# Rescheduling of the per-image statistics chain across Pool, PE, ACT and DVE, with triple-buffered beta and slope

A Trainium2 kernel in raw Bass, reviewed for correctness before it was run.

## The reference

~~~python
import numpy as np
import jax
import jax.numpy as jnp
def _softmax(x, axis=-1):
    return jax.nn.softmax(x, axis=axis)
def _gelu(x):
    return jax.nn.gelu(x, approximate=True)
def _silu(x):
    return jax.nn.silu(x)
def _sigmoid(x):
    return jax.nn.sigmoid(x)
def _layernorm(x, axis=-1, eps=1e-05):
    m = jnp.mean(x, axis=axis, keepdims=True)
    v = jnp.var(x, axis=axis, keepdims=True)
    return (x - m) / jnp.sqrt(v + eps)
def _scatter_add(tgt, idx, src, axis=0):
    return tgt.at[idx].add(src)
def _segment_sum(src, seg, n):
    return jax.ops.segment_sum(src, seg, n)
kernel_name = 'mk_conv_preact_d1_conv_nchw64_r2_b7154a'
def setup_inputs(seed: int=0):
    np.random.seed(seed)
    _w = jnp.asarray
    def _rec_inputs():
        import jax
        import jax.numpy as jnp
        _gk = jax.random.key(seed)
        x = -7.109e-05 + 0.9999 * jax.random.normal(jax.random.fold_in(_gk, 1), (16, 32, 128, 128), jnp.float32)
        return x
    x = _rec_inputs()
    def _L0_conv_setup():
        import jax, jax.numpy as jnp
        from jax import lax
        import numpy as np
        B, C, H, W = (16, 32, 128, 128)
        K = 3
        PAD = (K - 1) // 2
        key = jax.random.key(seed)
        ks = jax.random.split(key, 5)
        x = jax.random.normal(ks[0], (B, C, H, W), dtype=jnp.float32)
        w1 = jax.random.normal(ks[1], (C * K * K, C), dtype=jnp.float32) * 0.1
        b1 = jax.random.normal(ks[2], (C * K * K,), dtype=jnp.float32) * 0.1
        fscale = jax.random.normal(ks[3], (C,), dtype=jnp.float32) * 0.1
        conv_bias = jax.random.normal(ks[4], (C,), dtype=jnp.float32) * 0.1
        return {'x': x, 'w1': w1, 'b1': b1, 'fscale': fscale, 'conv_bias': conv_bias}
    _L0_conv_all = _L0_conv_setup()
    _L0_conv_in = {k: v for k, v in _L0_conv_all.items() if k in ('w1', 'b1', 'fscale', 'conv_bias')}
    del _L0_conv_all
    return {'x': x, 'L0_conv_w1': _L0_conv_in['w1'], 'L0_conv_b1': _L0_conv_in['b1'], 'L0_conv_fscale': _L0_conv_in['fscale'], 'L0_conv_conv_bias': _L0_conv_in['conv_bias']}
def reference(x, L0_conv_w1, L0_conv_b1, L0_conv_fscale, L0_conv_conv_bias):
    import jax
    import jax.numpy as jnp
    def _L0_conv_ref(x, w1, b1, fscale, conv_bias):
        import jax, jax.numpy as jnp
        from jax import lax
        import numpy as np
        B, C, H, W = (16, 32, 128, 128)
        K = 3
        PAD = (K - 1) // 2
        b, c, h, w = x.shape
        avg = x.mean(axis=(2, 3))
        dyn = avg @ w1.T + b1
        wk = jax.nn.sigmoid(dyn).reshape(b * c, 1, K, K)
        xf = x.reshape(1, b * c, h, w)
        y = lax.conv_general_dilated(xf, wk, window_strides=(1, 1), padding=[(PAD, PAD), (PAD, PAD)], feature_group_count=b * c, dimension_numbers=('NCHW', 'OIHW', 'NCHW'))
        y = y.reshape(b, c, h, w) + conv_bias[None, :, None, None]
        fs = fscale[None, :, None, None]
        return (x - y) * fs * x + y
    def _gn(v, G=32, eps=1e-05):
        B_, C_, H_, W_ = v.shape
        g = v.reshape(B_, G, C_ // G, H_, W_)
        m = jnp.mean(g, axis=(2, 3, 4), keepdims=True)
        s = jnp.var(g, axis=(2, 3, 4), keepdims=True)
        return ((g - m) / jnp.sqrt(s + eps)).reshape(v.shape)
    def _ln_c(v, eps=1e-06):
        m = jnp.mean(v, axis=1, keepdims=True)
        s = jnp.var(v, axis=1, keepdims=True)
        return (v - m) / jnp.sqrt(s + eps)
    def _ln_t(v, eps=1e-05):
        m = jnp.mean(v, axis=-1, keepdims=True)
        s = jnp.var(v, axis=-1, keepdims=True)
        return (v - m) / jnp.sqrt(s + eps)
    def _to_tokens(v):
        B_, C_, H_, W_ = v.shape
        return v.reshape(B_, C_, H_ * W_).transpose(0, 2, 1)
    def _from_tokens(t, like):
        B_, C_, H_, W_ = like.shape
        return t.transpose(0, 2, 1).reshape(B_, C_, H_, W_)
    x = x + _L0_conv_ref(_gn(x), L0_conv_w1, L0_conv_b1, L0_conv_fscale, L0_conv_conv_bias)
    return x
_drawn_inputs = setup_inputs
def setup_inputs(seed=0):
    import zlib
    import numpy as np
    out = dict(_drawn_inputs(seed))
    spreads = {}
    factors = {}
    for name, (base, spread) in spreads.items():
        noise = np.random.default_rng([zlib.crc32(name.encode()), seed]).standard_normal(out[name].shape)
        drawn = base * np.exp(spread * noise) if base else spread * noise
        out[name] = jnp.asarray(drawn.astype(out[name].dtype))
    for name, factor in factors.items():
        out[name] = (out[name] * factor).astype(out[name].dtype)
    return out
~~~

## The kernel before

This version passed the check below.

Parts that the change does not touch are left out, as marked.

~~~python
from contextlib import ExitStack
import numpy as np
import concourse.bass as bass
from concourse import mybir
F32 = mybir.dt.float32
ALU = mybir.AluOpType
ACT = mybir.ActivationFunctionType
AX_X = mybir.AxisListType.X
B, C, H, W = 16, 32, 128, 128
TAPS = 3
PARITIES, ROWS, SLOTS = 2, 16, 4
HALF = ROWS * SLOTS
PARTS = PARITIES * HALF
GROUPS = C // SLOTS
STEP = ROWS - 2
BLOCKS = (H - 2) // STEP
COLS = W // PARITIES
STRIDE = COLS + 2
SPAN = BLOCKS * COLS
PAIRED = 7
HALVED = BLOCKS - PAIRED
BANK = 512
BANKS = 2
START = BANK - PAIRED * COLS
END = BANK + HALVED * COLS
LAID = BLOCKS * STRIDE
CONV_TILES = 3
WARM = 176
AHEAD = 6
PIECES = ((0, 1), (1, BLOCKS))
IMAGE = H * W
EPS = 1e-5
TINY = 1e-18
SETS = TAPS * TAPS
MATRICES = GROUPS * TAPS
TRIPLES = HALF // TAPS
XBUFS, OBUFS = 5, 2
LOADS = 2
STORES = 2
FIRST_LOADS = 8
PAIR = 2
PAIRS = GROUPS // PAIR
INPUTS = TAPS * C + TAPS
_AT = {}
_N = 0
for _name, _width in (("average", PARTS), ("band", TAPS * HALF), ("turn", TAPS),
                      ("spread", INPUTS), ("phase", PARTS), ("counts", 1)):
    _AT[_name] = (_N, _N + _width)
    _N += _width
CONST_COLS = _N
def place():
    p = np.arange(PARTS)
    return p // HALF, p % HALF // SLOTS, p % SLOTS
# ... lines 54 to 56 left out
def constants():
# ... lines 58 to 62 left out
    def put(name, value):
        a, b = _AT[name]
        c[:value.shape[0], a:b] = value.reshape(value.shape[0], -1)
    new = np.where(row < ROWS - STEP, COLS, SPAN).astype(np.float32) / np.float32(IMAGE)
    put("average", same * new[:, None])
    put("counts", (row >= ROWS - STEP).astype(np.float32))
# ... lines 69 to 127 left out
def build(nc, x, w1r, gate, const, out):
    with ExitStack() as ctx:
        def sb(name, shape, dt=F32):
            return ctx.enter_context(nc.sbuf_tensor(name, shape, dt))
        def ps(name, shape):
            return ctx.enter_context(nc.psum_tensor(name, shape, F32))
        def sem(name):
            return ctx.enter_context(nc.semaphore(name))
# ... lines 136 to 146 left out
        neg_fcb = sb("neg_fcb", [PARTS, GROUPS])
        inv_neg_f = sb("inv_neg_f", [PARTS, GROUPS])
        warm = sb("warm", [PARTS, 1])
        def const_of(name):
            a, b = _AT[name]
            return cst[:, a:b]
        xs = sb("xs", [PARTS, XBUFS, GROUPS, BLOCKS, STRIDE])
        taps = sb("taps", [PARTS, 2, MATRICES * HALF])
        outs = sb("outs", [PARTS, OBUFS, GROUPS, SPAN])
        linear = sb("linear", [PARTS, GROUPS, SPAN])
        pieces = sb("pieces", [PARTS, 2, GROUPS, len(PIECES), 6])
        row_stats = sb("row_stats", [PARTS, 2, GROUPS, 2])
        shift = sb("shift", [PARTS, 2, 2, GROUPS])
        moments = sb("moments", [PARTS, 2, GROUPS])
        square = sb("square", [PARTS, GROUPS])
        dev_mean = sb("dev_mean", [PARTS, GROUPS])
        factors = sb("factors", [PARTS, 2, GROUPS])
        numbers = sb("numbers", [PARTS, 2, 4, GROUPS])
        VAR, G1, GP, CB = range(4)
        inv_std = sb("inv_std", [PARTS, 2, GROUPS])
        roots = sb("roots", [PARTS, 2, GROUPS])
        beta = sb("beta", [PARTS, 2, GROUPS])
        slope = sb("slope", [PARTS, 2, 2, GROUPS])
        neg_f = factors[:, 0]
        def neg_mean_of(j):
            return shift[:, j % 2, 1]
        avg = sb("avg", [PARTS, GROUPS])
        avg_cols = sb("avg_cols", [PARTS, INPUTS])
        avg_rows = sb("avg_rows", [PARTS, SLOTS * (PARTS + 1)])
        sig = sb("sig", [PARTS, GROUPS * SETS])
        tap = sb("tap", [PARTS, GROUPS, SETS])
        conv_ps = ps("conv_ps", [128, CONV_TILES, BANKS * BANK])
        stat_ps = ps("stat_ps", [128, 512])
        dyn_ps = ps("dyn_ps", [128, 512])
        band_ps = dyn_ps[:, 128:128 + TAPS * HALF]
        mean_ps = stat_ps[:, 0:GROUPS]
        zstats_ps = stat_ps[:, GROUPS:3 * GROUPS]
        avg_ps = stat_ps[0:INPUTS, 128:128 + PARTS]
        sums_ps = dyn_ps[:, 0:GROUPS * SETS]
        first_loaded = [sem(f"first_loaded{k}") for k in range(FIRST_LOADS)]
        x_loaded = [[sem(f"x_loaded{b}_{h}") for h in range(LOADS)] for b in range(XBUFS)]
        outs_free = [sem(f"outs_free{b}") for b in range(OBUFS)]
        gates_loaded = sem("gates_loaded")
# ... lines 190 to 246 left out
        def wait_for_x(eng, i, g):
# ... lines 248 to 250 left out
            else:
                eng.wait_ge(x_loaded[i % XBUFS][g // (GROUPS // LOADS)], 16 * (i // XBUFS + (i % XBUFS > 0)))
        @block.sync
        def _(sp):
            def load(i):
                per = GROUPS // LOADS
                for h in range(LOADS):
                    if i >= XBUFS:
                        sp.wait_ge(product_ready, GROUPS * (i - XBUFS) + per * (h + 1))
                        sp.wait_ge(linear_ready, GROUPS * (i - XBUFS) + per * (h + 1))
                    sp.dma_start(xs[:, i % XBUFS, per * h:per * (h + 1)].rearrange("p g k w -> p (g k w)"),
                                 x[i][:, per * h * LAID:per * (h + 1) * LAID]).then_inc(x_loaded[i % XBUFS][h], 16)
            def load_first():
                per = GROUPS // FIRST_LOADS
# ... lines 265 to 293 left out
        def _(pe):
            TOP, BOTTOM = slice(0, HALF), slice(HALF, PARTS)
            def average(rows, cols):
                return const_of("average")[rows, cols]
            def mean_even(j):
                pe.wait_ge(rows_done, j + 1)
                for cols in (TOP, BOTTOM):
                    nc.tensor.matmul(stat_ps[cols, 0:GROUPS], average(TOP, cols), row_stats[TOP, j % 2, :, 0],
                                     start=True, stop=False).then_inc(mean_half, 1)
            def mean_odd(j):
                pe.wait_ge(mean_half, 2 * j)
                for cols in (TOP, BOTTOM):
                    nc.tensor.matmul(stat_ps[cols, 0:GROUPS], average(BOTTOM, cols), row_stats[BOTTOM, j % 2, :, 0],
                                     start=False, stop=True).then_inc(mean_done, 1)
            def spread_even(j):
                pe.wait_ge(moments_ready, j + 1)
                for cols in (TOP, BOTTOM):
                    nc.tensor.matmul(stat_ps[cols, GROUPS:3 * GROUPS], average(TOP, cols),
                                     moments[TOP].rearrange("p a g -> p (a g)"),
                                     start=True, stop=False).then_inc(zstats_half, 1)
            def spread_odd(j):
                pe.wait_ge(zstats_half, 2 * j)
                for cols in (TOP, BOTTOM):
                    nc.tensor.matmul(stat_ps[cols, GROUPS:3 * GROUPS], average(BOTTOM, cols),
                                     moments[BOTTOM].rearrange("p a g -> p (a g)"),
                                     start=False, stop=True).then_inc(zstats_done, 1)
            def mean_whole(j):
                pe.wait_ge(rows_done, j + 1)
                nc.tensor.matmul(mean_ps, const_of("average"), row_stats[:, j % 2, :, 0],
                                 start=True, stop=True).then_inc(mean_done, 1)
            def spread_whole(j):
                pe.wait_ge(moments_ready, j + 1)
                nc.tensor.matmul(zstats_ps, const_of("average"), moments[:].rearrange("p a g -> p (a g)"),
                                 start=True, stop=True).then_inc(zstats_done, 1)
            def rows_of(rows, s, cols):
                return avg_rows[rows, s * PARTS + cols.start:s * PARTS + cols.stop]
            def averages_whole(j):
                pe.wait_ge(last_columns_set, 1)
                pe.wait_ge(avg_cols_ready, j + 1)
                nc.tensor.matmul(avg_ps, avg_cols[TOP], const_of("phase")[TOP],
                                 start=True, stop=True).then_inc(avg_rows_done, 1)
            def dynamics_whole(j):
                pe.wait_ge(constants_set, 1)
# ... lines 337 to 342 left out
            def averages(j):
                pe.wait_ge(avg_cols_ready, j + 1)
                for outs_of in (slice(0, HALF), slice(HALF, INPUTS)):
                    nc.tensor.matmul(stat_ps[outs_of, 128:128 + PARTS], avg_cols[TOP, outs_of], const_of("phase")[TOP],
                                     start=True, stop=True).then_inc(avg_rows_done, 1)
            def dynamics_first(j):
                at_least(pe, matrices_ready, matrix_steps(j))
                pe.wait_ge(avg_rows_ready, j + 1)
                for s in range(SLOTS):
                    for cols in (TOP, BOTTOM):
                        nc.tensor.matmul(sums_ps[cols], rows_of(TOP, s, cols), w1s[TOP, s],
                                         start=s == 0, stop=False).then_inc(dyn_half, 1)
            def dynamics_second(j):
                rest = slice(HALF, INPUTS)
                pe.wait_ge(dyn_half, 2 * SLOTS * j)
                for s in range(SLOTS):
                    for cols in (TOP, BOTTOM):
                        nc.tensor.matmul(sums_ps[cols], rows_of(rest, s, cols), w1s[rest, s],
                                         start=False, stop=s == SLOTS - 1).then_inc(dyn_done, 1)
            def tile(i, g, half):
                return conv_ps[half, (GROUPS * i + g) % CONV_TILES]
            def paired(i, g, given, taken, k, shift, start, stop):
                at = (TAPS * g + k) * HALF
                return nc.tensor.matmul(tile(i, g, taken)[:, START:BANK], taps[given, i % 2, at:at + HALF],
                                        xs[given, i % XBUFS, g, 0:PAIRED, 1 + shift:1 + shift + COLS],
                                        start=start, stop=stop)
            def halved(i, g, half, k, shift, start, stop):
                at = (TAPS * g + k) * HALF
                return nc.tensor.matmul(tile(i, g, half)[:, BANK:END], taps[half, i % 2, at:at + HALF],
                                        xs[half, i % XBUFS, g, PAIRED:BLOCKS, 1 + shift:1 + shift + COLS],
                                        start=start, stop=stop)
            def across_first(i, g):
                paired(i, g, TOP, BOTTOM, 2, 0, True, False)
                paired(i, g, BOTTOM, TOP, 0, 0, True, False)
            def across_second(i, g):
                paired(i, g, TOP, BOTTOM, 0, 1, False, False).then_inc(to_odd_done, 1)
                paired(i, g, BOTTOM, TOP, 2, -1, False, False).then_inc(to_even_done, 1)
            def own_halves(i, g):
                halved(i, g, TOP, 1, 0, True, False)
                halved(i, g, BOTTOM, 1, 0, True, False)
                halved(i, g, TOP, 2, -1, False, False)
                halved(i, g, BOTTOM, 0, -1, False, False)
                halved(i, g, TOP, 0, 1, False, True)
                halved(i, g, BOTTOM, 2, 1, False, True)
            def own_parity(i, g):
                n = GROUPS * i + g
                pe.wait_ge(to_even_done, n + 1)
                paired(i, g, TOP, TOP, 1, 0, False, True).then_inc(even_done, 1)
                pe.wait_ge(to_odd_done, n + 1)
                paired(i, g, BOTTOM, BOTTOM, 1, 0, False, True).then_inc(odd_done, 1)
            MEAN = {1: (0, 1), 2: (0, 14), 3: (1, 11)}
            SPREAD = {1: (0, 3), 2: (1, 2), 3: (1, 15)}
            AVERAGES = {1: (0, 9), 2: (1, 6), 3: (2, 4)}
            DYNAMICS = {1: (0, 11), 2: (1, 8), 3: (2, 6)}
            def following(place):
                i, at = place
                return (i + (at + 1) // (2 * GROUPS), (at + 1) % (2 * GROUPS))
            def chain(i, at):
                for j in range(i + 1, min(i + 3, B)):
                    mean = MEAN.get(j, (j - 2, 9))
                    spread = SPREAD.get(j, (j - 2, 13))
                    dynamics = DYNAMICS.get(j, (j - 1, 5))
                    if (i, at) == AVERAGES.get(j, (j - 1, 3)):
                        averages(j)
                    if (i, at) == dynamics:
                        dynamics_first(j)
                    if (i, at) == following(dynamics):
                        dynamics_second(j)
                    if (i, at) == mean:
                        mean_even(j)
                    if (i, at) == following(mean):
                        mean_odd(j)
                    if (i, at) == spread:
                        spread_even(j)
                    if (i, at) == following(spread):
                        spread_odd(j)
            def keep_warm(weights, moving, count):
                for _ in range(count):
                    nc.tensor.matmul(conv_ps[:, CONV_TILES - 1, BANK:BANK + WARM], weights, moving, start=True, stop=True)
            first = xs[:, 0, 0].rearrange("p k w -> p (k w)")
            pe.wait_ge(first_loaded[0], 16)
            for g in range(GROUPS + 1):
# ... lines 425 to 431 left out
            keep_warm(*still, 4)
            pe.wait_ge(r_ready, 1)
            keep_warm(*still, 1)
            averages_whole(0)
# ... lines 436 to 459 left out
        def _(dve):
            def bn(j, g):
                wait_for_x(dve, j, g)
                for k, (a, b) in enumerate(PIECES):
                    ins = nc.vector.bn_stats(pieces[:, j % 2, g, k, :], xs[:, j % XBUFS, g, a:b, 1:1 + COLS])
                ins.then_inc(pieces_done, 1)
            def rows(j):
                dve.wait_ge(counted_ready, j + 1)
                for g in range(GROUPS):
# ... lines 469 to 473 left out
            def whole_triples(j, first, last):
                shape = [PARTS, last - first, TAPS, TRIPLES, TAPS]
                values = tap[:, first:last].rearrange("p g (k q) -> p g k q", q=TAPS)
                nc.vector.tensor_tensor(
                    kept_of(j)[:, first:last, :, 0:TRIPLES * TAPS].rearrange("p g k (a q) -> p g k a q", q=TAPS),
                    bands[:, :, 0:TRIPLES * TAPS].rearrange("p k (a q) -> p k a q", q=TAPS).unsqueeze(1).to_broadcast(shape),
                    values.unsqueeze(3).to_broadcast(shape), ALU.mult).then_inc(matrices_ready, 1)
            def last_column(j):
                values = tap[:].rearrange("p g (k q) -> p g k q", q=TAPS)
                nc.vector.tensor_tensor(
                    kept_of(j)[:, :, :, HALF - 1],
                    bands[:, :, HALF - 1].unsqueeze(1).to_broadcast([PARTS, GROUPS, TAPS]),
                    values[:, :, :, (HALF - 1) % TAPS], ALU.mult).then_inc(matrices_ready, 1)
            def matrices(j):
                dve.wait_ge(tap_ready, j + 1)
# ... lines 489 to 495 left out
            def first_count():
                dve.wait_ge(pieces_done, GROUPS)
                nc.vector.tensor_scalar(pieces[:, 0, :, 1], pieces[:, 0, :, 1], const_of("counts"), None,
                                        ALU.mult).then_inc(counted_ready, 1)
            def first_moments():
                dve.wait_ge(rows_done, 1)
                dve.wait_ge(neg_mean_ready, 1)
                nc.vector.tensor_tensor(moments[:, 0], row_stats[:, 0, :, 0], neg_mean_of(0), ALU.add).then_inc(dev_ready, 1)
                dve.wait_ge(dev_ready, 1)
                nc.vector.tensor_tensor(square[:], moments[:, 0], moments[:, 0], ALU.mult).then_inc(square_ready, 1)
                dve.wait_ge(square_ready, 1)
                nc.vector.tensor_tensor(moments[:, 1], row_stats[:, 0, :, 1], square[:], ALU.add).then_inc(moments_ready, 1)
            def first_averages():
                dve.wait_ge(zstats_copied, 2)
                dve.wait_ge(r_ready, 1)
                nc.vector.tensor_tensor(avg[:], dev_mean[:], inv_std[:, 0], ALU.mult).then_inc(avg_ready, 1)
                dve.wait_ge(avg_ready, 1)
                nc.vector.tensor_tensor(avg_cols[:, 0:TAPS * C].rearrange("p (a g) -> p a g", g=GROUPS),
                                        const_of("spread")[:, 0:TAPS * C].rearrange("p (a g) -> p a g", g=GROUPS),
                                        avg[:].unsqueeze(1).to_broadcast([PARTS, TAPS * SLOTS, GROUPS]),
                                        ALU.mult).then_inc(avg_cols_ready, 1)
            def product(i, g):
                n = GROUPS * i + g
                if g == 0:
                    dve.wait_ge(beta_ready, i + 1)
                    at_least(dve, outs_free[i % OBUFS], 16 * STORES * (i // OBUFS))
                dve.wait_ge(even_done, n + 1)
                dve.wait_ge(odd_done, n + 1)
                nc.vector.scalar_tensor_tensor(
                    out=outs[:, i % OBUFS, g].rearrange("p (k w) -> p k w", w=COLS),
                    in0=xs[:, i % XBUFS, g, :, 1:1 + COLS], scalar=beta[:, i % 2, g:g + 1],
                    in1=conv_ps[:, n % CONV_TILES, START:END].rearrange("p (k w) -> p k w", w=COLS),
                    op0=ALU.add, op1=ALU.mult).then_inc(product_ready, 1)
            def add_last(g):
                dve.wait_ge(product_ready, GROUPS * (B - 1) + g + 1)
                dve.wait_ge(linear_ready, GROUPS * (B - 1) + g + 1)
                tile = outs[:, (B - 1) % OBUFS, g]
                nc.vector.tensor_tensor(tile, tile, linear[:, g], ALU.add).then_inc(last_ready, 1)
            for g in range(GROUPS):
                bn(0, g)
            dve.wait_ge(consts_loaded, 16)
            first_count()
            rows(0)
            nc.vector.tensor_copy(band_ps, const_of("band")).then_inc(constants_set, 1)
            nc.vector.tensor_copy(avg_cols[:, TAPS * C:], const_of("spread")[:, TAPS * C:]).then_inc(last_columns_set, 1)
            first_moments()
            dve.wait_ge(neg_f_ready, 1)
            nc.vector.reciprocal(inv_neg_f[:], neg_f).then_inc(inv_ready, 1)
            for g in range(4):
                bn(1, g)
            first_averages()
            for g in range(4, GROUPS):
                bn(1, g)
            dve.wait_ge(tap_ready, 1)
            last_column(0)
            first_matrices(0, 1)
            rows(1)
            first_matrices(1, PAIRS)
            for g in range(3):
                bn(2, g)
            def bn_ahead(j, first, last):
                if j < B:
                    for g in range(first, last):
                        bn(j, g)
            for i in range(B):
                nxt, stats = i + 1 < B, i + 2 < B
                if i == 0:
                    for g in range(5):
                        product(0, g)
                        bn(2, 3 + g)
                    product(0, 5)
                    rows(2)
                    matrices(1)
                    for g in range(6, GROUPS):
                        bn(3, g - 6)
                        product(0, g)
                    bn(3, 2)
                    bn(3, 3)
                elif i == 1:
                    for g in range(4):
                        product(1, g)
                        bn(3, 4 + g)
                    rows(3)
                    product(1, 4)
                    bn(4, 0)
                    product(1, 5)
                    bn(4, 1)
                    matrices(2)
                    product(1, 6)
                    bn_ahead(4, 2, 4)
                    product(1, 7)
                    bn_ahead(4, 4, AHEAD)
                else:
                    bn_ahead(i + 2, AHEAD, AHEAD + 1)
                    product(i, 0)
                    bn_ahead(i + 2, AHEAD + 1, GROUPS)
                    product(i, 1)
                    bn_ahead(i + 3, 0, 1)
                    if stats:
                        rows(i + 2)
                    product(i, 2)
                    bn_ahead(i + 3, 1, 2)
                    product(i, 3)
                    bn_ahead(i + 3, 2, 3)
                    product(i, 4)
                    if nxt:
                        matrices(i + 1)
# ... lines 603 to 612 left out
        def _(act):
# ... lines 614 to 616 left out
            def negative_mean(j):
                act.wait_ge(mean_done, 2 * j + 1)
                nc.scalar.activation(neg_mean_of(j), mean_ps, ACT.Identity, scale=-1.0).then_inc(neg_mean_ready, 1)
            def fill_margins(j):
                act.wait_ge(neg_mean_ready, j + 1)
# ... lines 622 to 625 left out
                nc.scalar.activation(between, neg_mean_of(j).unsqueeze(2).unsqueeze(3).to_broadcast(
                    [PARTS, GROUPS, PAIRED, 2]), ACT.Identity, scale=-1.0).then_inc(margins_ready, 1)
                nc.scalar.activation(xs[:, j % XBUFS, :, 0:BLOCKS:BLOCKS - 1, 0], neg_mean_of(j).unsqueeze(2).to_broadcast(
                    [PARTS, GROUPS, 2]), ACT.Identity, scale=-1.0).then_inc(margins_ready, 1)
            def centre(j, g):
                act.wait_ge(margins_ready, 2 * (j + 1))
                wait_for_x(act, j, g)
                whole = xs[:, j % XBUFS, g].rearrange("p k w -> p (k w)")
                nc.scalar.activation(whole, whole, ACT.Identity, bias=shift[:, j % 2, 1, g:g + 1]).then_inc(centred_ready, 1)
            def copy_stats(j):
                act.wait_ge(zstats_done, 2 * j + 1)
                nc.scalar.activation(numbers[:, j % 2, VAR], zstats_ps[:, GROUPS:], ACT.Identity,
                                     bias=eps[:, 0:1]).then_inc(zstats_copied, 1)
                nc.scalar.activation(dev_mean[:], zstats_ps[:, 0:GROUPS], ACT.Identity).then_inc(zstats_copied, 1)
            def copy_averages(j):
                act.wait_ge(avg_rows_done, 2 * j + 1)
# ... lines 642 to 650 left out
            def turn_weights():
                act.wait_ge(consts_loaded, 16)
                act.wait_ge(weights_loaded, 16)
                turned = w1s[:].rearrange("p s (g k q) -> p (s g) k q", k=TAPS, q=TAPS)
                for q in range(TAPS):
                    nc.scalar.activation(turned[:, :, 1, q], turned[:, :, 1, q], ACT.Identity,
                                         scale=const_of("turn")[:, q:q + 1]).then_inc(weights_turned, 1)
            def linear_part(i, g):
                n = GROUPS * i + g
                if g == 0:
                    act.wait_ge(gain_ready, i + 1)
                if g % PAIR == 0:
                    at_least(act, out_ready, PAIRS * (i - 1) + g // PAIR + 1)
                act.wait_ge(centred_ready, n + 1)
                nc.scalar.activation(linear[:, g], xs[:, i % XBUFS, g, :, 1:1 + COLS], ACT.Identity,
                                     bias=slope[:, i % 2, 1, g:g + 1], scale=slope[:, i % 2, 0, g:g + 1]).then_inc(linear_ready, 1)
            def count(j):
                act.wait_ge(consts_loaded, 16)
                act.wait_ge(pieces_done, GROUPS * (j + 1))
                nc.scalar.activation(pieces[:, j % 2, :, 1], pieces[:, j % 2, :, 1], ACT.Identity,
                                     scale=const_of("counts")).then_inc(counted_ready, 1)
            turn_weights()
            negative_mean(0)
            fill_margins(0)
            centre(0, 0)
            copy_stats(0)
            for g in range(1, 5):
                centre(0, g)
            copy_averages(0)
            centre(0, 5)
            sigmoid(0)
            centre(0, 6)
            count(1)
            centre(0, 7)
            COPY_STATS = {1: (0, 1), 2: (1, 2)}
            COPY_AVERAGES = {1: (0, 4), 2: (1, 4)}
            COUNT = {2: (0, 6), 3: (1, 5)}
            SIGMOID = {1: (0, 6), 2: (1, 6)}
            MEAN = {1: (0, 0), 2: (1, 0), 3: (1, 7)}
            for i in range(B):
                nxt = i + 1 < B
                for g in range(GROUPS):
                    for j in range(i + 1, min(i + 3, B)):
                        if (i, g) == COPY_STATS.get(j, (j - 1, 0)):
                            copy_stats(j)
                        if (i, g) == COPY_AVERAGES.get(j, (j - 1, 3)):
                            copy_averages(j)
                        if (i, g) == COUNT.get(j, (j - 2, 4)):
                            count(j)
                        if (i, g) == SIGMOID.get(j, (j - 1, 5)):
                            sigmoid(j)
                        if (i, g) == MEAN.get(j, (j - 2, 6)):
                            negative_mean(j)
                            fill_margins(j)
                    linear_part(i, g)
                    if nxt:
                        centre(i + 1, g)
        @block.gpsimd
        def _(pool):
            nc.gpsimd.memset(ones[:], 1.0).then_inc(ones_set, 1)
            nc.gpsimd.memset(minus_half[:], -0.5).then_inc(ones_set, 1)
            nc.gpsimd.memset(eps[:], EPS).then_inc(ones_set, 1)
            nc.gpsimd.memset(shift[:, :, 0], -1.0).then_inc(ones_set, 1)
            nc.gpsimd.memset(avg_rows[:], 0.0).then_inc(rows_cleared, 1)
            pool.wait_ge(gates_loaded, 16)
            nc.gpsimd.tensor_scalar(neg_fs[:], gates[:, 0], -1.0, None, ALU.mult).then_inc(sides_ready, 1)
            nc.gpsimd.tensor_scalar(above[:], gates[:, 0], TINY, None, ALU.is_ge).then_inc(sides_ready, 1)
            nc.gpsimd.tensor_scalar(below[:], gates[:, 0], -TINY, None, ALU.is_le).then_inc(sides_ready, 1)
            pool.wait_ge(sides_ready, 3)
            nc.gpsimd.tensor_tensor(usable[:], above[:], below[:], ALU.add).then_inc(usable_ready, 1)
            pool.wait_ge(usable_ready, 1)
            nc.gpsimd.tensor_tensor(neg_fs[:], neg_fs[:], usable[:], ALU.mult).then_inc(parts_ready, 1)
            nc.gpsimd.tensor_scalar(stand_in[:], usable[:], TINY, -TINY, ALU.mult, ALU.add).then_inc(parts_ready, 1)
            pool.wait_ge(parts_ready, 2)
            nc.gpsimd.tensor_tensor(neg_f, neg_fs[:], stand_in[:], ALU.add).then_inc(neg_f_ready, 1)
            pool.wait_ge(ones_set, 4)
            pool.wait_ge(consts_loaded, 16)
            pool.wait_ge(neg_f_ready, 1)
            def fill_sides():
                nc.gpsimd.tensor_tensor(neg_fcb[:], neg_f, gates[:, 1], ALU.mult).then_inc(factors_ready, 1)
                for k in range(2):
                    nc.gpsimd.tensor_copy(numbers[:, k, CB], gates[:, 1]).then_inc(sides_filled, 1)
                pool.wait_ge(factors_ready, 1)
                nc.gpsimd.tensor_tensor(factors[:, 1], neg_fcb[:], ones[:, 0:GROUPS], ALU.add).then_inc(sides_filled, 1)
                pool.wait_ge(sides_filled, 3)
            def deviation(j):
                pool.wait_ge(zstats_copied, 2 * (j + 1))
                nc.gpsimd.tensor_tensor(inv_std[:, j % 2], numbers[:, j % 2, VAR], minus_half[:], ALU.pow).then_inc(r_ready, 1)
            def second_moments(j):
                pool.wait_ge(rows_done, j + 1)
                pool.wait_ge(neg_mean_ready, j + 1)
                nc.gpsimd.tensor_tensor(moments[:, 0], row_stats[:, j % 2, :, 0], neg_mean_of(j),
                                        ALU.add).then_inc(dev_ready, 1)
                pool.wait_ge(dev_ready, j + 1)
                nc.gpsimd.tensor_tensor(square[:], moments[:, 0], moments[:, 0], ALU.mult).then_inc(square_ready, 1)
                pool.wait_ge(square_ready, j + 1)
                nc.gpsimd.tensor_tensor(moments[:, 1], row_stats[:, j % 2, :, 1], square[:], ALU.add).then_inc(moments_ready, 1)
            def average_columns(j):
                pool.wait_ge(r_ready, j + 1)
                nc.gpsimd.tensor_tensor(avg[:], dev_mean[:], inv_std[:, j % 2], ALU.mult).then_inc(avg_ready, 1)
                pool.wait_ge(avg_ready, j + 1)
                nc.gpsimd.tensor_tensor(avg_cols[:, 0:TAPS * C].rearrange("p (a g) -> p a g", g=GROUPS),
                                        const_of("spread")[:, 0:TAPS * C].rearrange("p (a g) -> p a g", g=GROUPS),
                                        avg[:].unsqueeze(1).to_broadcast([PARTS, TAPS * SLOTS, GROUPS]),
                                        ALU.mult).then_inc(avg_cols_ready, 1)
            def scales(j):
                n = numbers[:, j % 2]
                r = inv_std[:, j % 2].unsqueeze(1).to_broadcast([PARTS, 2, GROUPS])
                nc.gpsimd.tensor_tensor(n[:, G1:GP + 1], factors[:], r, ALU.mult).then_inc(g1_ready, 1)
                pool.wait_ge(g1_ready, j + 1)
                nc.gpsimd.tensor_tensor(roots[:], n[:, VAR:G1 + 1], r, ALU.mult).then_inc(roots_ready, 1)
                nc.gpsimd.tensor_tensor(slope[:, j % 2], n[:, GP:CB + 1], shift[:, j % 2], ALU.subtract).then_inc(gain_ready, 1)
                pool.wait_ge(roots_ready, j + 1)
                nc.gpsimd.tensor_tensor(beta[:, j % 2], roots[:, 0], inv_neg_f[:], ALU.mult).then_inc(beta_ready, 1)
            def scaled_taps(j):
                pool.wait_ge(sig_ready, j + 1)
                at_least(pool, matrices_ready, matrix_steps(j))
                nc.gpsimd.tensor_tensor(tap[:], sig[:].rearrange("p (g t) -> p g t", g=GROUPS),
                                        roots[:, 1].unsqueeze(2).to_broadcast([PARTS, GROUPS, SETS]),
                                        ALU.mult).then_inc(tap_ready, 1)
            def add_pair(i, k):
                n = GROUPS * i + PAIR * (k + 1)
                pool.wait_ge(product_ready, n)
                pool.wait_ge(linear_ready, n)
                tile = outs[:, i % OBUFS, PAIR * k:PAIR * (k + 1)].rearrange("p g n -> p (g n)")
                nc.gpsimd.tensor_tensor(tile, tile, linear[:, PAIR * k:PAIR * (k + 1)].rearrange("p g n -> p (g n)"),
                                        ALU.add).then_inc(out_ready, 1)
            fill_sides()
            deviation(0)
            pool.wait_ge(inv_ready, 1)
            pool.wait_ge(r_ready, 1)
            scales(0)
            scaled_taps(0)
            second_moments(1)
            deviation(1)
            average_columns(1)
            for i in range(B):
                nxt, stats = i + 1 < B, i + 2 < B
                if nxt:
                    scales(i + 1)
                add_pair(i, 0)
                if nxt and i != 1:
                    scaled_taps(i + 1)
                if stats and i > 0:
                    second_moments(i + 2)
                if i == 1:
                    scaled_taps(2)
                add_pair(i, 1)
                if stats and i > 1:
                    deviation(i + 2)
                    average_columns(i + 2)
                add_pair(i, 2)
                if i == 1:
                    deviation(3)
                    average_columns(3)
                if i == 0:
                    second_moments(2)
                if i < B - 1:
                    add_pair(i, 3)
                if i == 0:
                    deviation(2)
                    average_columns(2)
def kernel(x, L0_conv_w1, L0_conv_b1, L0_conv_fscale, L0_conv_conv_bias):
    from concourse import bacc
    from concourse.bass_utils import run_bass_kernel_spmd
    w1r, gate = lay_out_weights(np.asarray(L0_conv_w1), np.asarray(L0_conv_b1), np.asarray(L0_conv_fscale),
                                np.asarray(L0_conv_conv_bias))
    arrays = {"x": lay_out_image(np.asarray(x)), "w1r": w1r, "gate": gate, "const": constants()}
    nc = bacc.Bacc("TRN2", target_bir_lowering=False, num_devices=1)
    ins = [nc.dram_tensor(n, a.shape, mybir.dt.from_np(a.dtype), kind="ExternalInput").ap() for n, a in arrays.items()]
    out = nc.dram_tensor("out", (B, PARTS, GROUPS * SPAN), F32, kind="ExternalOutput").ap()
    build(nc, *ins, out)
    return gather_image(run_bass_kernel_spmd(nc, [arrays], core_ids=[0]).results[0]["out"])
~~~

## The change

The change shortens the path from the group-norm statistics to the convolution coefficients. On Pool, `deviation`, `average_columns` and `scales` become one function, with independent operations placed between dependent ones. Because `scales(j)` now runs while image j-2 is still being consumed, `beta` and `slope` get three slots (`SCALES = 3`). The start-up tables for the mean, spread, averages, dynamics, count and copy steps of images 1 to 3, and the DVE order in image 0, are retuned to match.

~~~diff
--- before.py
+++ after.py
@@ -34,8 +34,9 @@
 SETS = TAPS * TAPS
 MATRICES = GROUPS * TAPS
 TRIPLES = HALF // TAPS
 XBUFS, OBUFS = 5, 2
+SCALES = 3
 LOADS = 2
 STORES = 2
 FIRST_LOADS = 8
 PAIR = 2
@@ -164,10 +165,10 @@
         numbers = sb("numbers", [PARTS, 2, 4, GROUPS])
         VAR, G1, GP, CB = range(4)
         inv_std = sb("inv_std", [PARTS, 2, GROUPS])
         roots = sb("roots", [PARTS, 2, GROUPS])
-        beta = sb("beta", [PARTS, 2, GROUPS])
-        slope = sb("slope", [PARTS, 2, 2, GROUPS])
+        beta = sb("beta", [PARTS, SCALES, GROUPS])
+        slope = sb("slope", [PARTS, SCALES, 2, GROUPS])
         neg_f = factors[:, 0]
         def neg_mean_of(j):
             return shift[:, j % 2, 1]
         avg = sb("avg", [PARTS, GROUPS])
@@ -389,12 +390,12 @@
                 pe.wait_ge(to_even_done, n + 1)
                 paired(i, g, TOP, TOP, 1, 0, False, True).then_inc(even_done, 1)
                 pe.wait_ge(to_odd_done, n + 1)
                 paired(i, g, BOTTOM, BOTTOM, 1, 0, False, True).then_inc(odd_done, 1)
-            MEAN = {1: (0, 1), 2: (0, 14), 3: (1, 11)}
-            SPREAD = {1: (0, 3), 2: (1, 2), 3: (1, 15)}
-            AVERAGES = {1: (0, 9), 2: (1, 6), 3: (2, 4)}
-            DYNAMICS = {1: (0, 11), 2: (1, 8), 3: (2, 6)}
+            MEAN = {1: (0, 1), 2: (0, 12), 3: (1, 11)}
+            SPREAD = {1: (0, 4), 2: (0, 15), 3: (1, 14)}
+            AVERAGES = {1: (0, 9), 2: (1, 7)}
+            DYNAMICS = {1: (0, 11), 2: (1, 9)}
             def following(place):
                 i, at = place
                 return (i + (at + 1) // (2 * GROUPS), (at + 1) % (2 * GROUPS))
             def chain(i, at):
@@ -522,9 +523,9 @@
                 dve.wait_ge(even_done, n + 1)
                 dve.wait_ge(odd_done, n + 1)
                 nc.vector.scalar_tensor_tensor(
                     out=outs[:, i % OBUFS, g].rearrange("p (k w) -> p k w", w=COLS),
-                    in0=xs[:, i % XBUFS, g, :, 1:1 + COLS], scalar=beta[:, i % 2, g:g + 1],
+                    in0=xs[:, i % XBUFS, g, :, 1:1 + COLS], scalar=beta[:, i % SCALES, g:g + 1],
                     in1=conv_ps[:, n % CONV_TILES, START:END].rearrange("p (k w) -> p k w", w=COLS),
                     op0=ALU.add, op1=ALU.mult).then_inc(product_ready, 1)
             def add_last(g):
                 dve.wait_ge(product_ready, GROUPS * (B - 1) + g + 1)
@@ -559,18 +560,21 @@
                         bn(j, g)
             for i in range(B):
                 nxt, stats = i + 1 < B, i + 2 < B
                 if i == 0:
-                    for g in range(5):
+                    product(0, 0)
+                    bn(2, 3)
+                    for g in range(1, 5):
+                        bn(2, 3 + g)
                         product(0, g)
-                        bn(2, 3 + g)
+                    rows(2)
+                    bn(3, 0)
                     product(0, 5)
-                    rows(2)
+                    bn(3, 1)
                     matrices(1)
-                    for g in range(6, GROUPS):
-                        bn(3, g - 6)
-                        product(0, g)
+                    product(0, 6)
                     bn(3, 2)
+                    product(0, 7)
                     bn(3, 3)
                 elif i == 1:
                     for g in range(4):
                         product(1, g)
@@ -662,9 +666,9 @@
                 if g % PAIR == 0:
                     at_least(act, out_ready, PAIRS * (i - 1) + g // PAIR + 1)
                 act.wait_ge(centred_ready, n + 1)
                 nc.scalar.activation(linear[:, g], xs[:, i % XBUFS, g, :, 1:1 + COLS], ACT.Identity,
-                                     bias=slope[:, i % 2, 1, g:g + 1], scale=slope[:, i % 2, 0, g:g + 1]).then_inc(linear_ready, 1)
+                                     bias=slope[:, i % SCALES, 1, g:g + 1], scale=slope[:, i % SCALES, 0, g:g + 1]).then_inc(linear_ready, 1)
             def count(j):
                 act.wait_ge(consts_loaded, 16)
                 act.wait_ge(pieces_done, GROUPS * (j + 1))
                 nc.scalar.activation(pieces[:, j % 2, :, 1], pieces[:, j % 2, :, 1], ACT.Identity,
@@ -681,13 +685,13 @@
             sigmoid(0)
             centre(0, 6)
             count(1)
             centre(0, 7)
-            COPY_STATS = {1: (0, 1), 2: (1, 2)}
+            COPY_STATS = {1: (0, 2), 2: (1, 1)}
             COPY_AVERAGES = {1: (0, 4), 2: (1, 4)}
-            COUNT = {2: (0, 6), 3: (1, 5)}
+            COUNT = {2: (0, 5), 3: (1, 5)}
             SIGMOID = {1: (0, 6), 2: (1, 6)}
-            MEAN = {1: (0, 0), 2: (1, 0), 3: (1, 7)}
+            MEAN = {1: (0, 0), 2: (0, 7), 3: (1, 7)}
             for i in range(B):
                 nxt = i + 1 < B
                 for g in range(GROUPS):
                     for j in range(i + 1, min(i + 3, B)):
@@ -732,37 +736,39 @@
                     nc.gpsimd.tensor_copy(numbers[:, k, CB], gates[:, 1]).then_inc(sides_filled, 1)
                 pool.wait_ge(factors_ready, 1)
                 nc.gpsimd.tensor_tensor(factors[:, 1], neg_fcb[:], ones[:, 0:GROUPS], ALU.add).then_inc(sides_filled, 1)
                 pool.wait_ge(sides_filled, 3)
-            def deviation(j):
-                pool.wait_ge(zstats_copied, 2 * (j + 1))
-                nc.gpsimd.tensor_tensor(inv_std[:, j % 2], numbers[:, j % 2, VAR], minus_half[:], ALU.pow).then_inc(r_ready, 1)
-            def second_moments(j):
+            def second_moments(j, taps_too):
                 pool.wait_ge(rows_done, j + 1)
                 pool.wait_ge(neg_mean_ready, j + 1)
                 nc.gpsimd.tensor_tensor(moments[:, 0], row_stats[:, j % 2, :, 0], neg_mean_of(j),
                                         ALU.add).then_inc(dev_ready, 1)
+                if taps_too:
+                    scaled_taps(j - 1)
                 pool.wait_ge(dev_ready, j + 1)
                 nc.gpsimd.tensor_tensor(square[:], moments[:, 0], moments[:, 0], ALU.mult).then_inc(square_ready, 1)
                 pool.wait_ge(square_ready, j + 1)
                 nc.gpsimd.tensor_tensor(moments[:, 1], row_stats[:, j % 2, :, 1], square[:], ALU.add).then_inc(moments_ready, 1)
-            def average_columns(j):
-                pool.wait_ge(r_ready, j + 1)
-                nc.gpsimd.tensor_tensor(avg[:], dev_mean[:], inv_std[:, j % 2], ALU.mult).then_inc(avg_ready, 1)
-                pool.wait_ge(avg_ready, j + 1)
-                nc.gpsimd.tensor_tensor(avg_cols[:, 0:TAPS * C].rearrange("p (a g) -> p a g", g=GROUPS),
-                                        const_of("spread")[:, 0:TAPS * C].rearrange("p (a g) -> p a g", g=GROUPS),
-                                        avg[:].unsqueeze(1).to_broadcast([PARTS, TAPS * SLOTS, GROUPS]),
-                                        ALU.mult).then_inc(avg_cols_ready, 1)
             def scales(j):
+                pool.wait_ge(zstats_copied, 2 * (j + 1))
+                nc.gpsimd.tensor_tensor(inv_std[:, j % 2], numbers[:, j % 2, VAR], minus_half[:], ALU.pow).then_inc(r_ready, 1)
                 n = numbers[:, j % 2]
                 r = inv_std[:, j % 2].unsqueeze(1).to_broadcast([PARTS, 2, GROUPS])
+                pool.wait_ge(r_ready, j + 1)
+                if j > 0:
+                    nc.gpsimd.tensor_tensor(avg[:], dev_mean[:], inv_std[:, j % 2], ALU.mult).then_inc(avg_ready, 1)
                 nc.gpsimd.tensor_tensor(n[:, G1:GP + 1], factors[:], r, ALU.mult).then_inc(g1_ready, 1)
+                if j > 0:
+                    pool.wait_ge(avg_ready, j + 1)
+                    nc.gpsimd.tensor_tensor(avg_cols[:, 0:TAPS * C].rearrange("p (a g) -> p a g", g=GROUPS),
+                                            const_of("spread")[:, 0:TAPS * C].rearrange("p (a g) -> p a g", g=GROUPS),
+                                            avg[:].unsqueeze(1).to_broadcast([PARTS, TAPS * SLOTS, GROUPS]),
+                                            ALU.mult).then_inc(avg_cols_ready, 1)
                 pool.wait_ge(g1_ready, j + 1)
                 nc.gpsimd.tensor_tensor(roots[:], n[:, VAR:G1 + 1], r, ALU.mult).then_inc(roots_ready, 1)
-                nc.gpsimd.tensor_tensor(slope[:, j % 2], n[:, GP:CB + 1], shift[:, j % 2], ALU.subtract).then_inc(gain_ready, 1)
+                nc.gpsimd.tensor_tensor(slope[:, j % SCALES], n[:, GP:CB + 1], shift[:, j % 2], ALU.subtract).then_inc(gain_ready, 1)
                 pool.wait_ge(roots_ready, j + 1)
-                nc.gpsimd.tensor_tensor(beta[:, j % 2], roots[:, 0], inv_neg_f[:], ALU.mult).then_inc(beta_ready, 1)
+                nc.gpsimd.tensor_tensor(beta[:, j % SCALES], roots[:, 0], inv_neg_f[:], ALU.mult).then_inc(beta_ready, 1)
             def scaled_taps(j):
                 pool.wait_ge(sig_ready, j + 1)
                 at_least(pool, matrices_ready, matrix_steps(j))
                 nc.gpsimd.tensor_tensor(tap[:], sig[:].rearrange("p (g t) -> p g t", g=GROUPS),
@@ -775,42 +781,29 @@
                 tile = outs[:, i % OBUFS, PAIR * k:PAIR * (k + 1)].rearrange("p g n -> p (g n)")
                 nc.gpsimd.tensor_tensor(tile, tile, linear[:, PAIR * k:PAIR * (k + 1)].rearrange("p g n -> p (g n)"),
                                         ALU.add).then_inc(out_ready, 1)
             fill_sides()
-            deviation(0)
-            pool.wait_ge(inv_ready, 1)
-            pool.wait_ge(r_ready, 1)
             scales(0)
             scaled_taps(0)
-            second_moments(1)
-            deviation(1)
-            average_columns(1)
+            second_moments(1, False)
+            scales(1)
             for i in range(B):
                 nxt, stats = i + 1 < B, i + 2 < B
-                if nxt:
-                    scales(i + 1)
                 add_pair(i, 0)
-                if nxt and i != 1:
+                if stats and i > 0:
+                    second_moments(i + 2, True)
+                elif nxt:
                     scaled_taps(i + 1)
+                add_pair(i, 1)
+                if i == 0:
+                    second_moments(2, False)
                 if stats and i > 0:
-                    second_moments(i + 2)
-                if i == 1:
-                    scaled_taps(2)
-                add_pair(i, 1)
-                if stats and i > 1:
-                    deviation(i + 2)
-                    average_columns(i + 2)
+                    scales(i + 2)
                 add_pair(i, 2)
-                if i == 1:
-                    deviation(3)
-                    average_columns(3)
                 if i == 0:
-                    second_moments(2)
+                    scales(2)
                 if i < B - 1:
                     add_pair(i, 3)
-                if i == 0:
-                    deviation(2)
-                    average_columns(2)
 def kernel(x, L0_conv_w1, L0_conv_b1, L0_conv_fscale, L0_conv_conv_bias):
     from concourse import bacc
     from concourse.bass_utils import run_bass_kernel_spmd
     w1r, gate = lay_out_weights(np.asarray(L0_conv_w1), np.asarray(L0_conv_b1), np.asarray(L0_conv_fscale),
~~~

## The check

The check is the build for the chip, then a run in the instruction-level simulator with its race detector on. The run must end, and the outputs must be finite and agree with the reference within bounds. The ways it can end:

A. it passes
B. a data race: two accesses to the same memory (SBUF, PSUM or DRAM) that nothing orders, a PSUM bank conflict among them
C. a semaphore race: a wait that different increments can meet, or an increment or clear that is not ordered with a wait and can change what the wait sees
D. deadlock or hang: instructions wait on each other for ever, whether the build finds the cycle, the simulator stops, or the run times out
E. NaN or inf turns up in an output or on the way
F. wrong values: finite, but they differ from the reference by more than the check allows
G. a read of memory that was never written or still holds another tile's data, or an access out of bounds
H. the build refuses the kernel: no space, an operand or instruction that the hardware rules do not allow, or a check of the builder such as low-precision accumulation
I. the chip stops the program with an error

## The review, before the run

**inv_neg_f (least trusted).**
- DVE writes it once: `nc.vector.reciprocal(inv_neg_f[:], neg_f).then_inc(inv_ready, 1)`. Pool reads it in the last operation of `scales`: `beta[:, j % SCALES], roots[:, 0], inv_neg_f[:]`.
- Before the change, `pool.wait_ge(inv_ready, 1)` stood between `deviation(0)` and `scales(0)`. The diff deletes it with the lines around it and puts no wait on `inv_ready` back. The Pool block is shown whole, so none is hidden there.
- The remaining waits of `scales(0)` are `zstats_copied` >= 2 and Pool's own `r_ready`, `g1_ready` and `roots_ready`.
- `zstats_copied` traces back through ACT `copy_stats(0)`, PE `spread_whole(0)` and `moments_ready` >= 1 to the last instruction of `first_moments()`. DVE issues the reciprocal after that instruction, so the chain proves only that earlier DVE work is done.
- `neg_f_ready` runs the other way, from Pool to DVE.
- The long PE, ACT and Pool path means the reciprocal almost surely lands first, so the values should be right. No semaphore orders the write before the read, though, and a detector that follows orderings should report it.
- From image 1 on it is covered: `second_moments(1, False)` waits `rows_done` >= 2, and `rows(1)` follows the reciprocal on DVE.

**beta and slope, three slots.** `scales(i+2)` runs after `add_pair(i, 1)`, which waits product and linear counts of 8i+4. All uses of image i-1, the previous owner of the slot, are finished. Safe.

**roots, one slot.** The order is scales(0), taps(0), scales(1), taps(1), scales(2), taps(2) inside `second_moments(3, True)`, scales(3), and so on. Image 15 gets its taps in the `elif nxt` branch at i=14. No `scales(j+1)` precedes `scaled_taps(j)`.

**moments, one slot.** Each `second_moments(j+1)` follows `scales(j)`, whose `zstats_copied` wait proves `spread(j)` was read out. Safe.

**avg, avg_cols, dev_mean.** ACT performs `copy_averages(j-1)` before `copy_stats(j)`: for j=2 that is (0,4) before (1,1). So `zstats_copied` >= 2(j+1) also proves that the old columns were consumed. `avg_ready` is 1 from DVE, then j+1 from Pool, in order.

**numbers, shift, inv_std.** `copy_stats(j+2)` and `negative_mean(j+2)` come after `linear_part(j, 0)` waited `gain_ready` >= j+1. `negative_mean(2)` at (0,7) also meets this. Safe.

**stat_ps bank.** The PE order stays mean, spread, averages, dynamics for each image. At (0,12), `dynamics_second(1)` precedes `mean_even(2)`, and `dynamics_first(1)` already waited `avg_rows_ready`. Spread waits for moments, which wait for `neg_mean_ready`. PE writes and ACT reads of the bank still alternate.

**dyn_ps bank.** `dynamics_first` still waits on the matrices of the previous image. Safe.

**pieces and row_stats.** `count(2)` at (0,5) waits 24 pieces. `bn(2,7)` is now before `product(0,4)`, and `bn(3,0)` comes after `rows(2)`. The parity slots hold.

**Deadlock.** For i=0, `scales(2)` waits ACT (1,1). That needs `out_ready` >= 1 from `add_pair(0,0)`, already issued, and PE spread at (0,15) and (1,0). The spread needs `second_moments(2)` and `scaled_taps(1)`, both earlier on Pool. `rows(2)` after `product(0,4)` feeds mean at (0,12), the same distance as before (product 5 and step 14). In later images, ACT reaches `copy_stats(i+2)` with only `add_pair(i-1,3)` required. No cycle found.

**Space and shapes.** The extra slots cost 96 bytes per partition. `scaled_taps` is defined later than `second_moments` but is resolved when called. Operand shapes and the arithmetic are unchanged.

Chances: A 8%, B 85%, C 2%, D 2%, E 0.5%, F 1%, G 1%, H 0.3%, I 0.2%.

Forecast: B

## The result

The version failed with a data race.

~~~text
RaceCondition: Single-core race (core 0)
READ(inv_neg_f) without proper synchronization with prior op WRITE(inv_neg_f) which is DVE instruction #31, but this READ is only synchronized with DVE instructions through #30.
Prior Instruction I-2880 : DVE Reciprocal wait:S[neg_f_ready]>=1 out=[dt.float32@inv_neg_f_set:[[8, 128], [1, 8]]] in=[dt.float32@factors_set:[[16, 128], [1, 8]]]  update:S[inv_ready]++1
Current Instruction I-4932 :  PL TensorTensor wait:S[roots_ready]>=1 out=[dt.float32@beta_set:[[24, 128], [1, 8]]] in=[dt.float32@roots_set:[[16, 128], [1, 8]], dt.float32@inv_neg_f_set:[[8, 128], [1, 8]]] op=AluOpType.mult  update:S[beta_ready]++1
~~~

## The repair

A later version passed the same check. Against the failing version:

~~~diff
--- before.py
+++ after.py
@@ -776,18 +776,19 @@
                                         ALU.mult).then_inc(tap_ready, 1)
             def add_pair(i, k):
                 n = GROUPS * i + PAIR * (k + 1)
                 pool.wait_ge(product_ready, n)
                 pool.wait_ge(linear_ready, n)
                 tile = outs[:, i % OBUFS, PAIR * k:PAIR * (k + 1)].rearrange("p g n -> p (g n)")
                 nc.gpsimd.tensor_tensor(tile, tile, linear[:, PAIR * k:PAIR * (k + 1)].rearrange("p g n -> p (g n)"),
                                         ALU.add).then_inc(out_ready, 1)
             fill_sides()
+            pool.wait_ge(inv_ready, 1)
             scales(0)
             scaled_taps(0)
             second_moments(1, False)
             scales(1)
             for i in range(B):
                 nxt, stats = i + 1 < B, i + 2 < B
                 add_pair(i, 0)
                 if stats and i > 0:
                     second_moments(i + 2, True)
~~~

## Why

**The fault.** `inv_neg_f` has one writer, on DVE: `nc.vector.reciprocal(inv_neg_f[:], neg_f).then_inc(inv_ready, 1)`. Its reader is on Pool, the last operation of `scales`: `nc.gpsimd.tensor_tensor(beta[:, j % SCALES], roots[:, 0], inv_neg_f[:], ALU.mult)`.

In the passing version, Pool ran `deviation(0)`, then `pool.wait_ge(inv_ready, 1)` and `pool.wait_ge(r_ready, 1)`, then `scales(0)`. The change folded `deviation` into `scales` and deleted all three lines. The `r_ready` wait came back inside `scales` as `pool.wait_ge(r_ready, j + 1)`. The `inv_ready` wait came back nowhere, so no Pool instruction waited for the reciprocal before the first read.

**How the message arises.** The strongest indirect ordering from DVE to Pool runs as follows.
1. DVE issues the last operation of `first_moments()`, which raises `moments_ready`.
2. PE waits for that in `spread_whole(0)` and raises `zstats_done`.
3. ACT waits for that in `copy_stats(0)` and raises `zstats_copied` to 2.
4. Pool waits for `zstats_copied` at the head of `scales(0)`.

The reciprocal is the next instruction on DVE after step 1, so this chain stops one instruction short of it.

The tool says exactly that: the write is "DVE instruction #31", and the read is "only synchronized with DVE instructions through #30". A count agrees if `rows(0)` issues one instruction per group; part of its body is left out. There are 16 `bn_stats` (8 groups, 2 pieces), 1 in `first_count`, 8 in `rows(0)`, 2 `tensor_copy` and 3 in `first_moments`, which makes 30. The reciprocal is then #31.

The reader is the trip with j = 0. Its wait is `S[roots_ready]>=1`, which is `pool.wait_ge(roots_ready, j + 1)` at j = 0. Its output tensor is 24 wide, which is `SCALES * GROUPS`.

The waits the message prints do not help. `neg_f_ready` points from Pool to DVE, and `roots_ready` is Pool waiting on itself.

**The repair.** It is one line, `pool.wait_ge(inv_ready, 1)`, placed between `fill_sides()` and `scales(0)`. The reciprocal raises `inv_ready` on completion, so the write now precedes every Pool instruction issued after the wait. No code shown writes `inv_neg_f` again, so one wait serves all 16 images. This is a real ordering edge and cures the race.

It adds no cycle. In code order Pool raises `neg_f_ready`, which the reciprocal needs, before it reaches the new wait.

**What was not involved.** The repair leaves alone the third slot of `beta` and `slope`, the retuned step tables, the DVE order in image 0 and the merging of operations in `scales`. The repaired version passes with all of them in place.

**Not settled.** No chip run shows whether the read ever came early in time. Nor does any run show whether the values of the failing version would have been right. The effect of the wait on speed is not shown.

## On a chip

The fault is a real missing ordering: "Trainium Architecture — The Big Picture" in the Trainium skill says engines run in parallel and synchronise only through semaphores. Harm is unlikely in practice, judging by the code: the reciprocal directly follows the DVE operation that starts a PE, ACT and Pool chain, and the read ends that chain. If DVE were late, image 0 could get a wrong `beta`; no chip run is shown.

## The review in hindsight

The review was right in both letter and cause. The deciding step was to take the one-time buffer `inv_neg_f`, note that the diff "deletes it with the lines around it and puts no wait on `inv_ready` back", and then look for a substitute ordering. It did not stop at the missing wait. It followed `zstats_copied` back to the last instruction of `first_moments()` and saw that the reciprocal comes after it, which is the #30 against #31 of the tool's message.

It also separated timing from ordering: it expected the values to be right and still forecast a race, because nothing proves the order. Its remark that later images are covered through `rows_done` >= 2 fits the report, which names the read of image 0. The slots, banks and deadlock paths that it closed are consistent with the repaired version passing unchanged in those places.

## What to carry to other kernels

When functions are merged or start-up lines are deleted, list every wait that disappears and find where each comes back; here the `r_ready` wait returned and the `inv_ready` wait beside it did not. A wait that guards a buffer written only once is easy to lose, since it belongs to no loop.

When an indirect chain seems to cover the loss, find the exact producer instruction where it starts. A write issued one instruction later on that engine is not covered by that chain, however long the chain takes.
